# A change to a kernel

A Trainium2 kernel in raw Bass. Each change is traced through the code before it is run; then its result is given, and at the end why.

## The inputs

From the reference program:

~~~python
kernel_name = 'mk_perceiver_d1_seqx_r8_0be8db'
~~~

The reference program's inputs, by name, type and shape:

~~~text
x: float32 [1, 64, 512]
ctx_4096: float32 [1, 6272, 512]
L0_xattn_Wq: float32 [512, 4096]
L0_xattn_bq: float32 [4096]
L0_xattn_Wkv: float32 [512, 2048]
L0_xattn_bkv: float32 [2048]
L0_xattn_Wo: float32 [4096, 512]
L0_xattn_bo: float32 [512]
L0_attn_codes_attn: int32 [4, 512, 512]
L0_attn_scales_attn: float32 [4, 512, 8]
L0_attn_codes_gu: int32 [2, 1792, 512]
L0_attn_scales_gu: float32 [2, 1792, 8]
L0_attn_codes_down: int32 [512, 1792]
L0_attn_scales_down: float32 [512, 28]
L0_attn_lora_A_h: float32 [6, 16, 512]
L0_attn_lora_A_down: float32 [16, 1792]
L0_attn_lora_B_attn: float32 [4, 512, 16]
L0_attn_lora_B_gu: float32 [2, 1792, 16]
L0_attn_lora_B_down: float32 [512, 16]
L0_ffn_W_base: float32 [512, 512]
L0_ffn_b_base: float32 [512]
L0_ffn_enc0: float32 [32, 512]
L0_ffn_enc1: float32 [8, 512]
L0_ffn_coefs0: float32 [3, 512, 32]
L0_ffn_coefs1: float32 [3, 512, 8]
L0_ffn_mask0: bool [3, 512, 32]
L0_ffn_mask1: bool [3, 512, 8]
~~~

## The kernel

This version passes the check below. Parts that the changes do not touch are left out, as marked.

~~~python
from contextlib import ExitStack
import numpy as np
import concourse.bass as bass
from concourse import mybir
ALU = mybir.AluOpType
ACT = mybir.ActivationFunctionType
AX_X = mybir.AxisListType.X
F32 = mybir.dt.float32
F32R = mybir.dt.float32r
I32 = mybir.dt.int32
U16 = mybir.dt.uint16
U8 = mybir.dt.uint8
BF16 = mybir.dt.bfloat16
P = 128
HID = 512
KT = HID // P
TOK = 64
KEYS = 6272
D = 128
NKV = 8
G = 4
NH = NKV * G
ROWS = G * TOK
RT = ROWS // P
CT = 7
CHUNK = CT * P
NCH = KEYS // CHUNK
HALF = CHUNK // 2
SCALE = float(1.0 / np.sqrt(D))
# ... lines 30 to 51 left out
PIECE = CHUNK // 4
PIECES = KT * (CHUNK // PIECE)
# ... lines 54 to 60 left out
def wait_apart(eng, sem, value, passed):
    eng.wait_ge(sem, value)
    eng.sem_inc(passed, 1)
def perceiver_block(nc, x, ctx_t, wq, bq, wkv, bk, bv, wo, bo, codes, scales, lora_a, lora_a_down, lora_b,
                    lora_b_down, w_base, b_base, enc, coefs, mask, fourier, ident_in, out):
    with ExitStack() as top:
        def sem(name):
            return top.enter_context(nc.semaphore(name))
        where = {}
        def sb(stack, name, shape, dt):
            handle = stack.enter_context(nc.sbuf_tensor(name, shape, dt))
            where[name] = nc.sbuf_base - 4 * int(np.prod(shape[1:]))
# ... lines 73 to 76 left out
        ident = sb(top, "ident", [P, P], F32)
        acc = sb(top, "acc", [P, NKV, RT, D], F32)
        denom = sb(top, "denom", [P, NKV, RT], F32)
        mins = sb(top, "mins", [P, NKV, RT, 4], F32)
        bv_sb = sb(top, "bv_sb", [P, NKV], F32)
        phase1 = ExitStack()
        wkv_hi = sb(phase1, "wkv_hi", [P, KT, 2 * NKV * D], F32R)
        wkv_lo = sb(phase1, "wkv_lo", [P, KT, 2 * NKV * D], F32R)
        q_hi = sb(phase1, "q_hi", [P, NKV, ROWS], F32R)
        q_lo = sb(phase1, "q_lo", [P, NKV, ROWS], F32R)
        bk_sb = sb(phase1, "bk_sb", [P, NKV], F32)
        even_hi = sb(phase1, "ctx_even_hi", [P, KT, CHUNK], F32R)
        even_lo = sb(phase1, "ctx_even_lo", [P, KT, CHUNK], F32R)
        whole(nc, ctx_t, x, wq, bq, wkv, bk, bv, codes, scales, weights, wo, bo, lora_a, lora_a_down, lora_b, lora_b_down,
              w_base, b_base, enc, coefs, mask, fourier, ident_in, out, ident, acc, denom, mins, bk_sb, bv_sb, wkv_hi,
              wkv_lo, q_hi, q_lo, even_hi, even_lo, where, sem, sb, psum)
        phase1.close()
def whole(nc, ctx_t, x, wq, bq, wkv, bk, bv, codes, scales, weights, wo, bo, lora_a, lora_a_down, lora_b, lora_b_down,
          w_base, b_base, enc, coefs, mask, fourier, ident_in, out, ident, acc, denom, mins, bk_sb, bv_sb, wkv_hi,
          wkv_lo, q_hi, q_lo, even_hi, even_lo, where, sem, sb, psum):
    with ExitStack() as st:
        ctx_st = sb(st, "ctx_st", [P, PIECE], F32)
        ctx_hi = [even_hi, sb(st, "ctx_odd_hi", [P, KT, CHUNK], F32R)]
        ctx_lo = [even_lo, sb(st, "ctx_odd_lo", [P, KT, CHUNK], F32R)]
        v_hi = sb(st, "v_hi", [P, CT, 2 * D], F32R)
        v_lo = sb(st, "v_lo", [P, CT, 2 * D], F32R)
        k_hi = sb(st, "k_hi", [P, CHUNK], F32R)
        k_lo = sb(st, "k_lo", [P, CHUNK], F32R)
        probs = sb(st, "probs", [P, RT, CHUNK], F32)
        pt_hi = sb(st, "pt_hi", [P, CT, ROWS], F32R)
        pt_lo = sb(st, "pt_lo", [P, CT, ROWS], F32R)
        o_t = sb(st, "o_t", [P, ROWS], F32)
        small = sb(st, "drop_and_offsets", [P, RT + 4], F32)
        drop, offsets = small[:, 0:RT], small[:, RT:RT + 4]
        alpha = sb(st, "alpha", [P, 4, RT], F32)
        rowsum = sb(st, "rowsum", [P, 4, RT], F32)
        scale = sb(st, "scale", [P, TW], F32)
        code = sb(st, "code", [P, TW], I32)
        code16 = sb(st, "code16", [P, TW], BF16)
        slots = sb(st, "slots", [P, 7, TW], F32)
        p_kv = psum(st, "p_kv", [P, 2, 512])
        p_s = psum(st, "p_s", [P, 2, 512])
        p_t = psum(st, "p_t", [P, 2, 512])
        p_o = psum(st, "p_o", [P, 512])
        p_ot = psum(st, "p_ot", [P, 512])
        ctx_in, ctx_rounded, ctx_split = sem("ctx_in"), sem("ctx_rounded"), sem("ctx_split")
        kv_psum, kv_rounded, kv_split = sem("kv_psum"), sem("kv_rounded"), sem("kv_split")
        scores_psum, scores_out = sem("scores_psum"), sem("scores_out")
        stat_step, max_ready = sem("stat_step"), sem("max_ready")
        alpha_ready, exp_ready, denom_scaled = sem("alpha_ready"), sem("exp_ready"), sem("denom_scaled")
        pt_psum, pt_rounded, pt_split = sem("pt_psum"), sem("pt_rounded"), sem("pt_split")
        o_psum, o_out, ot_psum, ot_added = sem("o_psum"), sem("o_out"), sem("ot_psum"), sem("ot_added")
        code_in, scale_in = sem("code_in"), sem("scale_in")
        code_narrow, offsets_ready = sem("code_narrow"), sem("offsets_ready")
        act_lines, pool_lines, merged, joined = sem("act_lines"), sem("pool_lines"), sem("merged"), sem("joined")
        scaled, weight_out = sem("scaled"), sem("weight_out")
        pool_passed = sem("pool_passed")
        NB = NCH * NKV
        KV_USES = CT + 4
        ACT_LINES = ((1, 1), (2, 2), (4, 4), (5, 5))
        def v_use(s, h, t):
            return 2 + KV_USES * (4 * s + h // 2) + t
        def k_use(s, h, c):
            return 2 + KV_USES * (4 * s + h // 2) + CT + 2 * (h % 2) + c
        def v_bank(h, t):
            return (h // 2 + t) % 2
# ... lines 143 to 149 left out
        GU_FIRST = ATT_TILES
        GU_PAIRS = GU_COLS // 2
        GU_STEPS = GU_PAIRS + 1
        LAST = GU_COLS - 1
        UPPER = slice(TOK, 2 * TOK)
        LOWER = slice(0, TOK)
        FOUR = range(WO_SLOTS + 3 * KT // 2, WO_SLOTS + 3 * KT // 2 + KT // 2)
        AHEAD = ((0, 3), (3, 6), (6, 9), (9, 12), (12, 14), (14, 16), (16, 18), (18, 22))
        SUMMED = range(WO_SLOTS, WO_SLOTS + 3 * KT // 2)
        LAST_I = NB - 1
        def over(name, shape, place, skip=0):
            return nc.alloc_sbuf_tensor_at(name, shape, F32, offset=where[place] + skip)
        wkv_raw = over("wkv_raw", [P, KT, 2 * NKV * D], "wkv_lo")
        ctx_raw = over("ctx_raw", [P, KT, CHUNK], "ctx_even_lo")
        wq_sb = [over(f"wq_{name}", [P, KT, TW], f"ctx_odd_{name}", 5 * CHUNK) for name in ("hi", "lo")]
        bq_sb = over("bq_sb", [P, NH], "ctx_odd_lo", 5 * CHUNK + 4 * KT * TW)
        xt = over("xt", [P, KT, TOK], "acc", 4 * 4 * ROWS)
        q_f = over("q_f", [P, ROWS], "acc", 5 * 4 * ROWS)
        q_part = over("q_part", [P, TW // 2], "acc", 6 * 4 * ROWS)
        x_in_sb = over("x_in_sb", [TOK, HID], "probs")
        xhat = over("xhat0", [TOK, HID], "probs", 4 * HID)
        stats0 = over("stats0", [TOK, 6], "probs", 8 * HID)
        mv0 = over("mv0", [TOK, 4], "probs", 8 * HID + 32)
        co = over("co", [P, KT, NEXP, RR], "ctx_odd_hi", RING_ODD * 2 * TW * 4)
        cm = over("cm", [P, KT, NEXP, RR], "ctx_odd_hi", RING_ODD * 2 * TW * 4 + 4 * TW)
        ws = over("ws", [P, KT, RR], "ctx_odd_hi", RING_ODD * 2 * TW * 4)
        mk = nc.alloc_sbuf_tensor_at("mk", [P, KT, NEXP, RR], U8, offset=where["ctx_st"] + 384)
        ring_odd = over("ring_odd", [P, RING_ODD, 2, TW], "ctx_odd_hi")
        extra = over("extra_tiles", [P, EXTRA, TW], "ctx_odd_hi", RING_ODD * 2 * TW * 4)
        ring_hi = over("ring_hi", [P, KT, 2 * NKV * D], "wkv_hi")
        ring_lo = over("ring_lo", [P, KT, 2 * NKV * D], "wkv_lo")
        def place_in_turn(place, tensors):
            got, skip = [], 0
            for name, shape in tensors:
                got.append(over(name, shape, place, skip))
                skip += -(-4 * int(np.prod(shape[1:])) // 32) * 32
            return got
        row = [P, TW // 2]
        turned_rows = [P, KT, TOK]
        ot, qkv_sum, x_sb, bo_sb, x_bo, la, lb_qkv, lb_o, e_o = place_in_turn("ctx_even_hi", (
            ("ot", [P, NKV, ROWS]), ("qkv_sum", [P, KT, TW]), ("x_sb", row), ("bo_sb", row), ("x_bo", row),
            ("la", [P, KT, 7 * RANK]), ("lb_qkv", [3 * RANK, HID]), ("lb_o", [3 * 32 + RANK, HID]), ("e_o", [3 * 32 + RANK, TOK])))
        lb_gu, lad, en, e_f, e_qkv = place_in_turn("q_hi", (
            ("lb_gu", [RANK, 2, FFN]), ("lad", [P, FT, RANK]), ("en", [P, KT, RR]), ("e_f", [P, TOK]),
            ("e_qkv", [3 * RANK, TOK])))
        xa, av, zt, means = place_in_turn("k_hi", (
# ... lines 196 to 199 left out
        gate, ht = place_in_turn("pt_hi", (("gate", [P, 2, 5, 2 * P]), ("ht", [P, FT, TOK])))
        bb_sb, lb_d, e_d, w_four, z2t = place_in_turn("probs", (
            ("bb_sb", row), ("lb_d", [3 * 32 + RANK, HID]), ("e_d", [3 * 32 + RANK, TOK]), ("w_four", row), ("z2t", turned_rows)))
        e_small, = place_in_turn("o_t", (("e_small", [RANK, 4, TOK]),))
        stats, mv, spare, row_sums, two_idents = place_in_turn("ctx_st", (
            ("stats", [P, 2, 2, 6]), ("mv", [P, 2, 4]), ("spare", [P, 8]), ("row_sums", [P, 2]),
            ("two_idents", [P, TOK])))
        pb = [p_kv[:, 0], p_kv[:, 1], p_s[:, 0], p_s[:, 1], p_t[:, 0], p_t[:, 1], p_o[:], p_ot[:]]
        WO_BANK, TURN_BANK, RANK_BANK, QKV_BANK, DOWN_BANK = 2, 3, 4, 5, 7
        GU_BANKS = (5, 6, 2)
        w_in = [sem(f"w_in{i}") for i in range(WB)]
        w_used, small_in, late_in = sem("w_used"), sem("small_in"), sem("late_in")
        rows_in, gated_in = sem("rows_in"), sem("gated_in")
        x_in, ident_in_sb, vecs_in, coef_in = sem("x_in"), sem("ident_in_sb"), sem("vecs_in"), sem("coef_in")
        ln_step, var_ready, std_ready, xhat_ready = sem("ln_step0"), sem("var_ready0"), sem("std_ready0"), sem("xhat_ready0")
        xt_psum, xt_ready = sem("xt_psum0"), sem("xt_ready0")
        wq_in = [sem(f"wq_in{i}") for i in range(2)]
        q_psum, q_out, q_turned, q_biased = sem("q_psum"), sem("q_out"), sem("q_turned"), sem("q_biased")
        q_rounded, q_split = sem("q_rounded"), sem("q_split")
        first_in = [sem(f"first_in{k}") for k in range(KT)]
        first_rounded, first_split = sem("first_rounded"), sem("first_split")
        wkv_in = [sem(f"wkv_in{w}") for w in range(NKV + 1)]
        wkv_rounded, wkv_split, cleared = sem("wkv_rounded"), sem("wkv_split"), sem("cleared")
        masked, summed = sem("masked"), sem("summed")
        denom_summed, inverted, divided = sem("denom_summed"), sem("inverted"), sem("divided")
        attn_turned, attn_t = sem("attn_turned"), sem("attn_t")
        HALF_COLS = [slice(i * TW // 2, (i + 1) * TW // 2) for i in range(2)]
        HALVES = (LOWER, UPPER)
        rows = [(bo_sb[HALVES[i], :], bo[HALF_COLS[i]].partition_broadcast(TOK)) for i in range(2)]
        rows += [(x_sb[HALVES[i], :], x[:, HALF_COLS[i]]) for i in range(2)]
        smalls = [(la[:, :, 0:5 * RANK], lora_a[:, :, 0:5 * RANK]),
                  (la[:, :, 6 * RANK:7 * RANK], lora_a[:, :, 5 * RANK:6 * RANK]), (lb_qkv[:], lora_b[0:3 * RANK, 0:HID])]
        smalls += [(lb_o[32 * i:32 * i + RANK, :], lora_b[3 * RANK:4 * RANK, 0:HID]) for i in range(4)]
        gateds = [(lb_gu[:, 0, :], lora_b[4 * RANK:5 * RANK, :]), (lb_gu[:, 1, :], lora_b[5 * RANK:6 * RANK, :]),
                  (lad[:], lora_a_down), (en[:], enc)]
        late = [(lb_d[32 * i:32 * i + RANK, :], lora_b_down) for i in range(4)]
        late += [(bb_sb[HALVES[i], :], b_base[HALF_COLS[i]].partition_broadcast(TOK)) for i in range(2)]
        names = {}
        def tile_quarters(n):
            m = n % WB
            if m < RING_ODD:
                return ring_odd[:, m].rearrange("p t (b c) -> p (t b) c", b=2)
            pair, which = divmod(m - RING_ODD, 4)
            slab = ring_hi if which % 2 == 0 else ring_lo
            first = (which // 2 * NKV + 2 * pair) * D
            return slab[:, :, first:first + 2 * D]
        def tile_of(n, j):
            return tile_quarters(n)[:, 2 * j:2 * j + 2]
        def as_quarters(bank):
# ... lines 249 to 264 left out
        def wkv_piece(slab, w):
            if w == 0 or w == SECOND_KEY:
                return slab[:, :, (w // NKV) * D:(w // NKV + 1) * D]
            first = (w % 2 * NKV + w // 2 * 2) * D
            return slab[:, :, first:first + 2 * D]
# ... lines 270 to 276 left out
        def step(name):
            if name not in names:
                names[name] = sem(name)
# ... lines 280 to 282 left out
        def _(sp):
            def load_ctx(s, piece, first=False):
                if not first:
                    sp.wait_ge(ctx_split, PIECES * (s - 1) + piece)
                k, q = piece // 4, piece % 4
                sp.dma_start(ctx_st[:], ctx_t[s, k, :, q * PIECE:(q + 1) * PIECE]).then_inc(ctx_in, 16)
            def codes_of(n, first=False):
                if not first:
                    sp.wait_ge(code_narrow, n)
                sp.dma_start(code[:], codes[n]).then_inc(code_in, 16)
            def scales_of(n, first=False):
                if not first:
                    sp.wait_ge(scaled, n)
                for b in range(2):
                    sp.dma_start(scale[b * QBLK:(b + 1) * QBLK, :],
                                 scales[n, b].partition_broadcast(QBLK)).then_inc(scale_in, 16)
            def load_slot(n):
                if n >= WB:
                    old = n - WB
                    if old in SUMMED:
                        sp.wait_ge(step("qkv_summed"), max(1, old - SUMMED[0] - KT + 1))
                    else:
                        sp.wait_ge(w_used, old + 1 if old < SUMMED[0] else old + 1 - len(SUMMED))
                if WO_SLOTS <= n < SLOTS and n not in FOUR:
                    sp.wait_ge(weight_out, 16 * (tile_number(n, 1) + 1))
                for j in range(2):
                    sp.dma_start(tile_of(n, j), as_quarters(tile_source(n, j))).then_inc(w_in[n % WB], 16)
            def tile_out(n):
                sp.wait_ge(scaled, n + 1)
                sp.dma_start(weights[n], slots[:, 3, :]).then_inc(weight_out, 16)
            def ring_slots(h):
                first, end = AHEAD[h]
                freed = (end - 1 - RING_ODD) // 4
                if freed < 0:
                    sp.wait_ge(kv_psum, k_use(NCH - 2, NKV - 2, 1) + 1)
                else:
                    sp.wait_ge(kv_psum, k_use(NCH - 1, 2 * freed, 1) + 1)
                for n in range(first, end):
                    load_slot(n)
            def load_wq(h):
                if h >= 2:
                    sp.wait_ge(q_psum, h - 1)
                sp.dma_start(wq_sb[h % 2][:], wq[:, :, h * TW:(h + 1) * TW]).then_inc(wq_in[h % 2], 16)
            def load_wkv(w):
                sp.dma_start(wkv_piece(wkv_raw, w), wkv_piece(wkv, w)).then_inc(wkv_in[w], 16)
            sp.dma_start(x_in_sb[:], x).then_inc(x_in, 16)
            sp.dma_start(ctx_raw[:, 0], ctx_t[0, 0]).then_inc(first_in[0], 16)
            sp.dma_start(ident[:], ident_in).then_inc(ident_in_sb, 16)
            sp.dma_start(ctx_raw[:, 2], ctx_t[0, 2]).then_inc(first_in[2], 16)
            load_wq(0)
            load_wkv(1)
            load_wq(1)
            codes_of(0, True)
            scales_of(0, True)
            load_wq(2)
            for w in range(2, 4):
                load_wkv(w)
            codes_of(1)
            def chunk(s, last):
                piece = 0
                for pair in range(NKV // 2):
                    n = NKV * s + 2 * pair
                    start = n == 0
                    def load(q):
                        if not last and q < PAIR_PIECES[pair]:
                            load_ctx(s + 1, piece + q, start and q == 0)
                    end = last and pair == NKV // 2 - 1
                    if start:
                        load_wq(3)
                    load(0)
                    codes_of(n + 2)
                    if start:
                        load_wq(4)
                    load(1)
                    if start:
# ... lines 358 to 366 left out
                    if last and pair == 0:
                        for dst, src in ((co, coefs), (mk, mask)):
                            sp.dma_start(dst[:], src).then_inc(coef_in, 16)
# ... lines 370 to 379 left out
                    if end:
                        ring_slots(2 * pair + 1)
                        for dst, src in rows:
                            sp.dma_start(dst, src).then_inc(rows_in, 16)
                        sp.wait_ge(step("lb_o_cleared"), 1)
                        for dst, src in smalls:
                            sp.dma_start(dst, src).then_inc(small_in, 16)
                        sp.wait_ge(scores_psum, 4 * NB)
                        for dst, src in gateds:
                            sp.dma_start(dst, src).then_inc(gated_in, 16)
# ... lines 390 to 401 left out
            sp.wait_ge(pt_psum, 4 * NB)
            for slot in range(WB + 6, SLOTS):
                load_slot(slot)
            sp.wait_ge(step("lb_d_cleared"), 1)
            for dst, src in late:
                sp.dma_start(dst, src).then_inc(late_in, 16)
            for slot in range(SLOTS, ITEMS):
                load_slot(slot)
            sp.wait_ge(step("final"), 1)
            sp.dma_start(out[:, HALF_COLS[0]], res[LOWER, :]).then_inc(step("stored"), 16)
            sp.wait_ge(step("stored"), 32)
        @block.gpsimd
        def _(pool):
            def split_ctx(s, piece, half):
# ... lines 416 to 418 left out
                nc.gpsimd.tensor_tensor(ctx_lo[half][:, k, keys], ctx_st[:], ctx_hi[half][:, k, keys].bitcast(F32),
                                        ALU.subtract).then_inc(ctx_split, 1)
# ... lines 421 to 426 left out
            def line(j, slot):
                nc.gpsimd.tensor_scalar(slots[:, slot, :], code16[:], LINES[j][0], LINES[j][1], ALU.mult,
                                        ALU.add).then_inc(pool_lines, 1)
# ... lines 430 to 441 left out
            def join(n):
                wait_apart(pool, merged, 6 * n + 6, pool_passed)
                nc.gpsimd.tensor_tensor(slots[:, 0, :], slots[:, 0, :], slots[:, 4, :], ALU.subtract).then_inc(joined, 1)
# ... lines 445 to 452 left out
                nc.gpsimd.tensor_tensor(place, slots[:, 0, :], scale[:], ALU.mult).then_inc(scaled, 1)
            def sum_coefs():
                wait_apart(pool, coef_in, 32, pool_passed)
                nc.gpsimd.tensor_copy(cm[:], mk[:]).then_inc(masked, 1)
                wait_apart(pool, masked, 1, pool_passed)
                nc.gpsimd.tensor_tensor(cm[:], cm[:], co[:], ALU.mult).then_inc(masked, 1)
                wait_apart(pool, masked, 2, pool_passed)
                nc.gpsimd.tensor_tensor(ws[:], cm[:, :, 0, :], cm[:, :, 1, :], ALU.add).then_inc(masked, 1)
                wait_apart(pool, masked, 3, pool_passed)
                nc.gpsimd.tensor_tensor(ws[:], ws[:], cm[:, :, 2, :], ALU.add).then_inc(summed, 1)
            def add_rowsum(i, h):
                wait_apart(pool, alpha_ready, i + 1, pool_passed)
                nc.gpsimd.tensor_tensor(denom[:, h, :], denom[:, h, :], alpha[:, h % 4, :], ALU.mult).then_inc(
                    denom_scaled, 1)
                wait_apart(pool, denom_scaled, i + 1, pool_passed)
                wait_apart(pool, exp_ready, 2 * i + 2, pool_passed)
                nc.gpsimd.tensor_tensor(denom[:, h, :], denom[:, h, :], rowsum[:, h % 4, :], ALU.add).then_inc(
                    denom_summed, 1)
            for k, (j, _) in enumerate(ACT_LINES):
                m = nc.gpsimd.memset(offsets[:, k:k + 1], LINES[j][1])
            m.then_inc(offsets_ready, 1)
            nc.gpsimd.memset(mins[:], HIGHEST)
            nc.gpsimd.memset(denom[:], 0.0)
            nc.gpsimd.memset(acc[:, 0:NKV // 2], 0.0).then_inc(cleared, 1)
            for dst, src in ((bq_sb, bq), (bk_sb, bk), (bv_sb, bv)):
                pool.dma_start(dst[:], src).then_inc(vecs_in, 16)
            narrow(0, True)
            first_lines(0, True)
            def chunk(s, par, last):
                piece = 0
                for pair in range(NKV // 2):
                    n = NKV * s + 2 * pair
                    def split(q):
                        if not last and q < PAIR_PIECES[pair]:
                            split_ctx(s + 1, piece + q, 1 - par)
                    if s == 0 and pair == 1:
                        wait_apart(pool, q_split, NKV, pool_passed)
                        nc.gpsimd.memset(acc[:, NKV // 2:NKV], 0.0).then_inc(cleared, 1)
                    if last and pair == 1:
                        sum_coefs()
                    end = last and pair == NKV // 2 - 1
                    last_line(n)
                    narrow(n + 1)
                    split(0)
                    add_rowsum(n, 2 * pair)
                    join(n)
                    first_lines(n + 1)
                    split(1)
                    split(2)
# ... lines 502 to 505 left out
                    if end:
# ... lines 507 to 509 left out
                        nc.gpsimd.tensor_tensor(x_bo[:], x_sb[:], bo_sb[:], ALU.add).then_inc(step("x_bo"), 1)
                        nc.gpsimd.memset(la[:, :, 5 * RANK:6 * RANK], 0.0).then_inc(step("la_apart"), 1)
                        nc.gpsimd.tensor_tensor(two_idents[:], ident[:, 0:TOK], ident[:, TOK:P], ALU.add).then_inc(
# ... lines 513 to 534 left out
            join(NB + 1)
        @block.tensor
        def _(pe):
            def project_keys(bank, half, h, c, k):
                cols = slice(h * D, (h + 1) * D)
                keys = slice(c * HALF, (c + 1) * HALF)
                m = split_matmuls(nc, p_kv[:, bank, 0:HALF], wkv_hi[:, k, cols], wkv_lo[:, k, cols],
                                  ctx_hi[half][:, k, keys], ctx_lo[half][:, k, keys],
                                  start=(k == 0), stop=(k == KT - 1))
                if k == KT - 1:
                    m.then_inc(kv_psum, 1)
            def static_first(i):
                return isinstance(i, int) and i == 0
            def turn_output(i):
                pe.wait_ge(o_out, i + 1)
                if not static_first(i):
                    pe.wait_ge(ot_added, i)
                for r in range(RT):
                    m = nc.tensor.transpose(p_ot[:, r * D:(r + 1) * D], o_t[:, r * P:(r + 1) * P], ident[:])
                m.then_inc(ot_psum, 1)
            def turn_probs(i, c, skip):
                if c == 0:
                    pe.wait_ge(exp_ready, 2 * i + 2)
                if not skip:
                    pe.wait_ge(pt_split, 4 * i + c - 1)
                for t in range(2 * c, min(2 * c + 2, CT)):
                    for r in range(RT):
                        col = (t % 2) * ROWS + r * P
                        m = nc.tensor.transpose(p_t[:, c % 2, col:col + P], probs[:, r, t * P:(t + 1) * P], ident[:])
                m.then_inc(pt_psum, 1)
            def query_product(h):
                pe.wait_ge(wq_in[h % 2], 16 * (h // 2 + 1))
                if h >= 1:
                    pe.wait_ge(q_out, h)
                for k in range(KT):
                    for i in range(2):
                        m = nc.tensor.matmul(p_o[HALVES[i], 0:TW // 2], xt[:, k], wq_sb[h % 2][:, k, HALF_COLS[i]],
                                             start=(k == 0), stop=(k == KT - 1))
                m.then_inc(q_psum, 1)
            def query_turn(h):
                pe.wait_ge(q_out, h + 1)
                if h >= 1:
                    pe.wait_ge(q_biased, h)
                for k in range(2):
                    m = nc.tensor.transpose(p_ot[:, ROWS + k * P:ROWS + (k + 1) * P], q_part[:, k * D:(k + 1) * D], ident[:])
                m.then_inc(q_turned, 1)
            def scores(i, h, kuse, static):
                if i < NKV:
                    pe.wait_ge(q_split, h + 1)
                for c in range(2):
                    pe.wait_ge(kv_split, kuse + c + 1)
                    for r in range(RT):
# ... lines 587 to 593 left out
            def values(s, h, half, queries={}):
                if s == 0:
                    pe.wait_ge(wkv_split, wkv_turn(h + 1) + 1)
                for t in range(CT):
# ... lines 598 to 602 left out
                    cols = slice((NKV + h) * D, (NKV + h + 2) * D)
                    for k in range(KT):
                        keys = slice(t * P, (t + 1) * P)
                        m = split_matmuls(nc, p_kv[:, v_bank(h, t), 0:2 * D], ctx_hi[half][:, k, keys],
                                          ctx_lo[half][:, k, keys], wkv_hi[:, k, cols], wkv_lo[:, k, cols],
                                          start=(k == 0), stop=(k == KT - 1))
                    m.then_inc(kv_psum, 1)
            def prev_values(s, h):
# ... lines 611 to 615 left out
                if static_first(i):
# ... lines 617 to 619 left out
                d = slice((hp % 2) * D, (hp % 2 + 1) * D)
                for t in range(CT):
                    m = split_matmuls(nc, p_o[:, 0:ROWS], v_hi[:, t, d], v_lo[:, t, d], pt_hi[:, t], pt_lo[:, t],
# ... lines 623 to 642 left out
            def turn(src, dst):
                for k in range(2):
                    m = nc.tensor.transpose(dst[:, k * P:(k + 1) * P], src[:, k * P:(k + 1) * P], ident[:])
# ... lines 646 to 651 left out
            def swap_moments(n):
                pe.wait_ge(step("moments"), n + 1)
                for i in range(2):
                    m = nc.tensor.matmul(pb[TURN_BANK][HALVES[i], 3 * P:3 * P + 6], ident[:, HALVES[1 - i]],
# ... lines 656 to 662 left out
            def turn_attention(h):
# ... lines 664 to 666 left out
                for r in range(RT):
                    m = nc.tensor.transpose(pb[h % 2][:, r * P:(r + 1) * P], acc[:, h, r, :], ident[:])
# ... lines 669 to 736 left out
                turn_probs(i, 2, False)
                turn_probs(i, 3, False)
                if i == 1:
                    query_turn(7)
            pe.wait_ge(cleared, 1)
            for _ in range(8):
                nc.tensor.matmul(p_t[:, 0, 0:2 * P], acc[:, 0, 0, :], acc[:, 0, :, :].rearrange("p r d -> p (r d)"),
                                 start=True, stop=True)
            pe.wait_ge(wkv_split, 1)
            for k in range(KT):
                for c in range(2):
                    pe.wait_ge(first_split, FIRST_DONE[k][c])
                    project_keys(k_bank(NKV - 1, c), 0, 0, c, k)
                if k == 0:
                    pe.wait_ge(ident_in_sb, 16)
                    pe.wait_ge(xhat_ready, 1)
                    for kx in range(KT):
                        t = nc.tensor.transpose(p_ot[:, kx * TOK:(kx + 1) * TOK], xhat[:, kx * P:(kx + 1) * P],
                                                ident[0:TOK, 0:TOK])
                    t.then_inc(xt_psum, 1)
            pe.wait_ge(xt_ready, 1)
            query_product(0)
            query_turn(0)
            for h in range(NKV):
                block_work(0, h, 0, True, False)
            for s2 in range(0, NCH // 2 - 1):
                for h in range(NKV):
                    block_work(2 * s2 + 1, h, 1, False, False)
                for h in range(NKV):
                    block_work(2 * s2 + 2, h, 0, False, False)
            for h in range(NKV):
                block_work(NCH - 2, h, 1, False, False)
            for h in range(NKV):
                block_work(NCH - 1, h, 0, False, True)
            def fold(k):
                slot = FOUR[k // 2]
                pe.wait_ge(w_in[slot % WB], 32 * (slot // WB + 1))
                for i in range(2):
                    m = nc.tensor.matmul(pb[DOWN_BANK][i * TOK:i * TOK + RR, 0:TW // 2], ws[:, k, :],
                                         tile_of(slot, k % 2)[:, i], start=(k == 0), stop=(k == KT - 1))
                return m
            turn_attention(5)
            turn_attention(6)
            prev_values(NCH, 0)
            project_out(5, 0)
            turn_output(NB - 1)
# ... lines 783 to 805 left out
            for k in range(KT):
                i = k // 2
                nc.tensor.matmul(wo_psum[HALVES[i], k % 2 * P:(k % 2 + 1) * P], zts[k], ident[:], start=(k % 2 == 0),
# ... lines 809 to 828 left out
            def turn_gated(c):
# ... lines 830 to 832 left out
                for j in range(2 if c < GU_PAIRS else 1):
                    m = nc.tensor.transpose(pb[c % 2][:, j * P:(j + 1) * P], gate[:, c % 2, 4, j * P:(j + 1) * P],
                                            ident[:])
                m.then_inc(step("h_turned"), 1)
            def gated_pair(c):
# ... lines 838 to 843 left out
                for j in range(2):
                    for i in range(2):
                        col = (2 * c + i) * 2 * P
                        m = nc.tensor.matmul(bank[HALVES[i], j * 2 * P:(j + 1) * 2 * P], e_small[:, 1 + j],
                                             lb_gu[:, j, col:col + 2 * P], start=False, stop=(j == 1))
                m.then_inc(step("gu_psum"), 1)
            def gated_last():
# ... lines 851 to 861 left out
                for j in range(2):
                    for i in range(2):
                        col = LAST * 2 * P + i * P
                        m = nc.tensor.matmul(bank[HALVES[i], j * P:(j + 1) * P], e_small[:, 1 + j],
                                             lb_gu[:, j, col:col + P], start=False, stop=(j == 1))
# ... lines 867 to 915 left out
        def _(act):
# ... lines 917 to 921 left out
            def round_values(s, h, t):
                round_kv(v_use(s, h, t), v_hi[:, t], p_kv[:, v_bank(h, t), 0:2 * D])
            def round_probs(i, c):
                act.wait_ge(pt_psum, 4 * i + c + 1)
                n = min(2, CT - 2 * c)
                nc.scalar.activation(pt_hi[:, 2 * c:2 * c + n, :].rearrange("p t q -> p (t q)"),
                                     p_t[:, c % 2, 0:n * ROWS], ACT.Copy).then_inc(pt_rounded, 1)
            def output_out(i):
                act.wait_ge(o_psum, i + 1)
                nc.scalar.activation(o_t[:], p_o[:, 0:ROWS], ACT.Copy).then_inc(o_out, 1)
# ... lines 932 to 947 left out
            def load_table(function, place):
                nc.scalar.activation(spare[:, place:place + 1], ident[:, 0:1], function)
# ... lines 950 to 952 left out
            def divide(h):
                act.wait_ge(inverted, h + 1)
                act.wait_ge(ot_added, (NCH - 1) * NKV + h + 1)
                for r in range(RT):
# ... lines 957 to 963 left out
            def round_first(k, c, n):
                act.wait_ge(first_in[k], 16)
                keys = slice(c * HALF, (c + n) * HALF)
                nc.scalar.activation(even_hi[:, k, keys], ctx_raw[:, k, keys], ACT.Copy).then_inc(first_rounded, 1)
            def round_wkv(w):
                act.wait_ge(wkv_in[w], 16)
                nc.scalar.activation(wkv_piece(wkv_hi, w), wkv_piece(wkv_raw, w), ACT.Copy).then_inc(wkv_rounded, 1)
            def block_work(s, h, half, first, last):
# ... lines 972 to 978 left out
                for r in range(RT):
                    nc.scalar.activation(probs[:, r, :], probs[:, r, :], ACT.Exp, bias=mins[:, h, r, now:now + 1],
# ... lines 981 to 1080 left out
        def _(dve):
            def split_kv(use, dst, src, hi, bias=None):
                dve.wait_ge(kv_rounded, use + 1)
                if bias is None:
                    nc.vector.tensor_tensor(dst, src, hi.bitcast(F32), ALU.subtract).then_inc(kv_split, 1)
                else:
                    nc.vector.scalar_tensor_tensor(dst, src, bias, hi.bitcast(F32), ALU.add,
                                                   ALU.subtract).then_inc(kv_split, 1)
# ... lines 1089 to 1091 left out
            def split_probs(i, c):
                dve.wait_ge(pt_rounded, 4 * i + c + 1)
                n = min(2, CT - 2 * c)
                nc.vector.tensor_tensor(pt_lo[:, 2 * c:2 * c + n, :].rearrange("p t q -> p (t q)"),
                                        p_t[:, c % 2, 0:n * ROWS],
                                        pt_hi[:, 2 * c:2 * c + n, :].rearrange("p t q -> p (t q)").bitcast(F32),
                                        ALU.subtract).then_inc(pt_split, 1)
            def add_output(i, h):
# ... lines 1100 to 1102 left out
                for r in range(RT):
                    m = nc.vector.scalar_tensor_tensor(acc[:, h, r, :], acc[:, h, r, :], alpha[:, par, r:r + 1],
                                                       p_ot[:, r * D:(r + 1) * D], ALU.mult, ALU.add)
                m.then_inc(ot_added, 1)
            def score_stats(i, h, half):
                now = 0 if half else 3
                for c in range(2):
                    for r in range(RT):
                        bank = p_s[:, r, 0:HALF] if c == 0 else p_kv[:, k_bank((h - 1) % NKV, r), 0:HALF]
                        dve.wait_ge(scores_psum, 4 * i + 2 * c + r + 1)
                        nc.vector.tensor_scalar(probs[:, r, c * HALF:(c + 1) * HALF], bank, -SCALE, None,
                                                ALU.mult, ALU.min,
                                                accum_out=mins[:, h, r, 1 + c:2 + c]).then_inc(scores_out, 1)
                dve.wait_ge(scores_out, 4 * i + 4)
                nc.vector.tensor_reduce(mins[:, h, :, now], mins[:, h, :, half:half + 3],
                                        AX_X, ALU.min).then_inc(stat_step, 1)
                dve.wait_ge(stat_step, i + 1)
                nc.vector.tensor_tensor(drop, mins[:, h, :, now], mins[:, h, :, 3 - now], ALU.subtract).then_inc(
# ... lines 1121 to 1149 left out
            def attention_t(h):
                dve.wait_ge(attn_turned, h + 1)
                nc.vector.tensor_scalar(ot[:, h, :], pb[h % 2][:, 0:ROWS], bv_sb[:, h:h + 1], None,
                                        ALU.add).then_inc(attn_t, 1)
# ... lines 1154 to 1156 left out
            def sum_q_k(n):
# ... lines 1158 to 1160 left out
                nc.vector.tensor_tensor(sum_quarters(n), tile_quarters(q), tile_quarters(k),
                                        ALU.add).then_inc(step("q_k_summed"), 1)
            def sum_v(n):
# ... lines 1164 to 1167 left out
                nc.vector.tensor_tensor(dst, dst, tile_quarters(p), ALU.add).then_inc(step("qkv_summed"), 1)
            def sum_rows(n, dst, bank, other):
                nc.vector.scalar_tensor_tensor(dst[:], bank[:, 0:TW // 2], 1.0, other[:], ALU.mult, ALU.add,
                                               accum_out=row_sums[:, n:n + 1]).then_inc(step("rows"), 1)
            def center(n, rows, dst, name):
# ... lines 1173 to 1175 left out
                nc.vector.tensor_scalar(means[:], pb[RANK_BANK][:, 2 * P:2 * P + TOK], 1.0 / HID, None,
                                        ALU.mult).then_inc(step("mean"), 1)
                dve.wait_ge(step("mean"), n + 1)
                dve.wait_ge(step("turned"), TURNS.index(name) + 1)
                nc.vector.tensor_tensor(dst[:], pb[TURN_BANK][:, 0:KT * TOK].rearrange("p (k t) -> p k t", k=KT),
                                        means[:].unsqueeze(1).broadcast_to([P, KT, TOK]),
                                        ALU.subtract).then_inc(step("copied"), 1)
            def spread(n):
# ... lines 1184 to 1188 left out
                nc.vector.tensor_scalar(mv[:, n, 2:3], mv[:, n, 1:2], EPS, None, ALU.add).then_inc(step("variance"), 1)
# ... lines 1190 to 1196 left out
            def finish_query(h):
# ... lines 1198 to 1200 left out
                for i in range(2):
                    m = nc.vector.tensor_tensor(q_f[:, i * P:(i + 1) * P].rearrange("p (k t) -> p k t", k=2),
                                                p_ot[:, ROWS:2 * ROWS].rearrange("p (k i t) -> p k i t", k=2, i=2)[:, :, i],
                                                bq_sb[:, G * h + 2 * i:G * h + 2 * i + 2].unsqueeze(2).broadcast_to(
                                                    [P, 2, TOK]), ALU.add)
# ... lines 1206 to 1209 left out
                nc.vector.tensor_tensor(q_lo[:, h], q_f[:], q_hi[:, h].bitcast(F32), ALU.subtract).then_inc(q_split, 1)
            def split_first(part, k, c, n):
                dve.wait_ge(first_rounded, part + 1)
                keys = slice(c * HALF, (c + n) * HALF)
                nc.vector.tensor_tensor(even_lo[:, k, keys], ctx_raw[:, k, keys], even_hi[:, k, keys].bitcast(F32),
                                        ALU.subtract).then_inc(first_split, 1)
            def split_wkv(w):
                dve.wait_ge(wkv_rounded, wkv_turn(w) + 1)
                nc.vector.tensor_tensor(wkv_piece(wkv_lo, w), wkv_piece(wkv_raw, w), wkv_piece(wkv_hi, w).bitcast(F32),
                                        ALU.subtract).then_inc(wkv_split, 1)
            def block_work(s, h, half, first, last):
# ... lines 1221 to 1247 left out
                if h % 2 == 0:
                    for t in range(CT):
                        split_kv(v_use(s, h, t), v_lo[:, t], p_kv[:, v_bank(h, t), 0:2 * D], v_hi[:, t])
# ... lines 1251 to 1281 left out
            dve.wait_ge(x_in, 16)
            nc.vector.bn_stats(stats0[:], x_in_sb[:]).then_inc(ln_step, 1)
            dve.wait_ge(ln_step, 1)
            nc.vector.bn_aggr(mv0[:, 0:2], stats0[:]).then_inc(ln_step, 1)
            dve.wait_ge(ln_step, 2)
            nc.vector.tensor_scalar(mv0[:, 2:3], mv0[:, 1:2], EPS, None, ALU.add).then_inc(var_ready, 1)
            split_wkv(0)
            dve.wait_ge(std_ready, 1)
            nc.vector.reciprocal(mv0[:, 2:3], mv0[:, 3:4]).then_inc(ln_step, 1)
            dve.wait_ge(ln_step, 3)
            nc.vector.tensor_scalar(xhat[:], x_in_sb[:], mv0[:, 0:1], mv0[:, 2:3], ALU.subtract,
                                    ALU.mult).then_inc(xhat_ready, 1)
            for part, (k, c, n) in enumerate(FIRST_PARTS):
                split_first(part, k, c, n)
                if part == 2:
                    dve.wait_ge(xt_psum, 1)
                    nc.vector.tensor_copy(xt[:], p_ot[:, 0:KT * TOK].rearrange("p (k t) -> p k t", k=KT)).then_inc(
                        xt_ready, 1)
            dve.wait_ge(vecs_in, 48)
            for c in range(2):
                split_keys(c, k_bank(NKV - 1, c), 0, c)
            finish_query(0)
            split_wkv(1)
            dve.wait_ge(cleared, 1)
            for h in range(NKV):
                block_work(0, h, 0, True, False)
            for s2 in range(0, NCH // 2 - 1):
                for h in range(NKV):
                    block_work(2 * s2 + 1, h, 1, False, False)
                for h in range(NKV):
                    block_work(2 * s2 + 2, h, 0, False, False)
            for h in range(NKV):
                block_work(NCH - 2, h, 1, False, False)
            for h in range(NKV):
                block_work(NCH - 1, h, 0, False, True)
            attention_t(5)
            attention_t(6)
            sum_q_k(0)
            sum_q_k(1)
            add_output(NB - 1, NKV - 1)
            invert(NKV - 1)
            sum_v(0)
            attention_t(7)
            sum_v(1)
            dve.wait_ge(step("x_bo"), 1)
            dve.wait_ge(w_used, WO_SLOTS)
# ... lines 1328 to 1336 left out
            nc.vector.tensor_scalar(av[:], pb[QKV_BANK][:, 0:TW // 2], 1.0 / 3.0, None, ALU.mult).then_inc(step("av"), 1)
# ... lines 1338 to 1345 left out
            nc.vector.tensor_scalar(y[:], pb[WO_BANK][:, 0:TW // 2], mv[:, 0, 2:3], None, ALU.mult).then_inc(step("y"), 1)
# ... lines 1347 to 1353 left out
            nc.vector.tensor_tensor(y_xa[:], y[:], xa[:], ALU.add).then_inc(step("y_plus_xa"), 1)
# ... lines 1355 to 1366 left out
            for c in range(GU_STEPS):
# ... lines 1368 to 1370 left out
                nc.vector.tensor_scalar(gate[:, c % 2, 1, 0:w], gate[:, c % 2, 0, 0:w], 1.0, None, ALU.add).then_inc(
# ... lines 1372 to 1375 left out
                nc.vector.tensor_tensor(gate[:, c % 2, 3, 0:w], gate[:, c % 2, 2, 0:w], bank[:, 0:w],
                                        ALU.mult).then_inc(step("silu"), 1)
# ... lines 1378 to 1380 left out
                nc.vector.tensor_tensor(gate[:, c % 2, 4, 0:w], gate[:, c % 2, 3, 0:w], bank[:, w:2 * w],
                                        ALU.mult).then_inc(step("h_ready"), 1)
# ... lines 1383 to 1401 left out
            nc.vector.tensor_tensor(sums[:], xb[:], bb_sb[:], ALU.add).then_inc(step("with_bb"), 1)
# ... lines 1403 to 1406 left out
            nc.vector.scalar_tensor_tensor(res[:], pb[WO_BANK][:, 0:TW // 2], mv[:, 1, 2:3], sums[:], ALU.mult,
                                           ALU.add).then_inc(step("final"), 1)
# ... lines 1409 to 1417 left out
def kernel(**inputs):
# ... lines 1419 to 1436 left out
    for m in range(4):
        lb[m * RANK:(m + 1) * RANK, 0:HID] = a["L0_attn_lora_B_attn"][m].T
# ... lines 1439 to 1442 left out
    laid = {
        "x": a["x"].reshape(TOK, HID),
        "ctx_t": a["ctx_4096"].reshape(NCH, CHUNK, KT, P).transpose(0, 2, 3, 1),
        "wq": k_tiles(a["L0_xattn_Wq"]),
        "bq": a["L0_xattn_bq"].reshape(NH, D).T,
        "wkv": k_tiles(a["L0_xattn_Wkv"]),
        "bk": a["L0_xattn_bkv"][:NKV * D].reshape(NKV, D).T,
        "bv": a["L0_xattn_bkv"][NKV * D:].reshape(NKV, D).T,
        "wo": a["L0_xattn_Wo"].reshape(NH, D, HID),
# ... lines 1452 to 1454 left out
        "lora_a": k_tiles(a["L0_attn_lora_A_h"].reshape(6 * RANK, HID).T),
# ... lines 1456 to 1463 left out
        "fourier": k_tiles(fourier_matrix(HID)),
        "ident": _np.eye(P, dtype=_np.float32),
# ... lines 1466 to 1472 left out
    args.append(nc.dram_tensor("out_x", (TOK, HID), _mybir.dt.float32, kind="ExternalOutput").ap())
    perceiver_block(nc, *args)
    r = _run(nc, [arrays], core_ids=[0])
    return r.results[0]["out_x"].reshape(1, TOK, HID)
~~~

## The check

Each version is built for the chip and then run in the instruction-level simulator with its race detector on. The run must end, and the outputs must be finite and agree with the reference within bounds. A version can fail by a data race, a semaphore race, a deadlock, NaN or inf, wrong values, a read of memory that it has not written, or a refusal by the build. The simulator fills memory that was never written with NaN and refuses most reads of bytes that still belong to an earlier tile.

## Change 1, to the kernel above

~~~diff
--- before.py
+++ after.py
@@ -106,6 +106,8 @@
         pt_hi = sb(st, "pt_hi", [P, CT, ROWS], F32R)
         pt_lo = sb(st, "pt_lo", [P, CT, ROWS], F32R)
         o_t = sb(st, "o_t", [P, ROWS], F32)
+        probs_r = nc.alloc_sbuf_tensor_at("probs_r", [P, RT, CHUNK], F32R, offset=where["probs"])
+        ident_r = nc.alloc_sbuf_tensor_at("ident_r", [P, P], F32R, offset=where["ident"])
         small = sb(st, "drop_and_offsets", [P, RT + 4], F32)
         drop, offsets = small[:, 0:RT], small[:, RT:RT + 4]
         alpha = sb(st, "alpha", [P, 4, RT], F32)
@@ -117,6 +119,7 @@
         p_kv = psum(st, "p_kv", [P, 2, 512])
         p_s = psum(st, "p_s", [P, 2, 512])
         p_t = psum(st, "p_t", [P, 2, 512])
+        p_t_r = p_t[:].bitcast(F32R)
         p_o = psum(st, "p_o", [P, 512])
         p_ot = psum(st, "p_ot", [P, 512])
         ctx_in, ctx_rounded, ctx_split = sem("ctx_in"), sem("ctx_rounded"), sem("ctx_split")
@@ -560,7 +563,7 @@
                 for t in range(2 * c, min(2 * c + 2, CT)):
                     for r in range(RT):
                         col = (t % 2) * ROWS + r * P
-                        m = nc.tensor.transpose(p_t[:, c % 2, col:col + P], probs[:, r, t * P:(t + 1) * P], ident[:])
+                        m = nc.tensor.transpose(p_t_r[:, c % 2, col:col + P], probs_r[:, r, t * P:(t + 1) * P], ident_r[:])
                 m.then_inc(pt_psum, 1)
             def query_product(h):
                 pe.wait_ge(wq_in[h % 2], 16 * (h // 2 + 1))
~~~

### Trace

1. The diff, hunk by hunk. Hunk one adds `probs_r`, an F32R tensor of [P, RT, CHUNK] at `where["probs"]`, and `ident_r`, an F32R tensor of [P, P] at `where["ident"]`. Hunk two adds `p_t_r`, an F32R bitcast of both `p_t` banks. Hunk three makes `turn_probs` write `p_t_r`, read `probs_r`, and use `ident_r`. No semaphore, count or loop bound changes.

2. Are the addresses right? `where[name] = nc.sbuf_base - 4 * int(np.prod(shape[1:]))` runs inside `sb` for each tensor. `ident` comes from `sb(top, ...)`: 128 × 4 = 512 bytes per partition. `probs` comes from `sb(st, ...)`: RT is 256/128 = 2 and CHUNK is 896, so 7168 bytes. Both aliases have exactly those extents and 4-byte elements, so index [r, t*P] names the same bytes as before. `where` reaches `whole` as an argument, and both entries exist before the new lines.

3. Does placing the aliases early disturb later allocations? Previously every `alloc_sbuf_tensor_at` in print came after all the `sb` calls. Now `small`, `alpha`, `rowsum`, `scale`, `code`, `code16` and `slots` follow two of them. The places later used by `over` in print are `wkv_lo`, `ctx_even_*`, `ctx_odd_*`, `acc`, `probs`, `k_hi`, `q_hi`, `pt_hi`, `o_t`, `ctx_st` and `wkv_hi`, all recorded before the new lines. A call at a fixed offset asks for no fresh space, so growth should be nil.

4. Index run of `turn_probs`. For c = 0, t is 0 and 1 and r is 0 and 1; col is 0, 128, 256, 384, so the last slice ends at 512, the bank's end. For c = 1 and c = 2, the banks are 1 and 0 with the same columns. For c = 3, t is 6 only, giving columns 0 to 255 of bank 1. `p_t[:].bitcast(F32R)` keeps shape [P, 2, 512], since both dtypes have four bytes. Each output stays in one bank.

5. Ordering. The writer of `probs` is ScalarE's Exp, and PE waits `exp_ready >= 2 * i + 2` at c = 0. For i = 0 that is 2; a middle i = 27 gives 56; the last, i = 55, gives 112. The bank reuse wait `pt_split >= 4 * i + c - 1` is untouched, as is `m.then_inc(pt_psum, 1)`. PE completes matmuls in order, so that increment covers all transposes of the call. A faster transpose cannot pass these waits.

6. Who writes the bytes under the new names? No printed line writes `probs_r` or `ident_r`. The bytes are written through `probs` by Exp, and through `ident` by `sp.dma_start(ident[:], ident_in)`. PE waits `ident_in_sb >= 16` before its first transpose, which precedes every `turn_probs`. By address the memory is therefore initialised and ordered. A check that goes by tensor name could still object to an F32R operand without an F32R producer, and the Trainium skill does not say whether one exists.

7. Is the instruction legal? Data and identity are both F32R, and so is the output. The Trainium skill's PSUM page says that a TensorE transpose writes its input dtype uncast, so an F32R output matches. Its half-word pairing hazard concerns only 1- and 2-byte elements. The output has unit step and starts at columns that are multiples of 128.

8. Is precision lost? `round_probs` writes `pt_hi` as an F32R copy of `p_t`, and `split_probs` forms `pt_lo = p_t - pt_hi`. If the transpose reduced the data to F32R, `pt_lo` would become zero and the probabilities would keep only the rounded part. The output is stated to be uncast, and a transpose moves data rather than accumulating products, so the full fp32 bits should survive. The readers use the F32 view of `p_t`, which has equal width. Whether the F32R input path itself rounds in transpose mode is not stated. If it did, `rowsum` would still come from unrounded values, leaving a small relative error.

9. Do accumulation bits matter? The warm-up matmuls write `p_t[:, 0, 0:2 * P]` with `start=True`, and nothing accumulates in `p_t` across `turn_probs`. The 4-byte transpose has the same footprint as before. ScalarE and VectorE reads remain behind `pt_psum` and `pt_rounded`.

10. Weighing. Addresses, ranges and waits all close. The riskiest new access is PE's read of `probs_r`, ordered by `pe.wait_ge(exp_ready, 2 * i + 2)` and carried exactly if transposes move bits uncast. What remains is a possible build refusal of an unrounded F32R operand, then wrong values from input rounding. Neither is certain on the printed lines. The forecast is a pass, held with moderate confidence.

Verdict before the run: it passes the check (chance of passing: 62 in 100).

### Result

The version read memory that it had not written, or went out of bounds.

~~~text
RuntimeError: Attempt to read data for sbuf tensor ident_r_50 (id: 30) accessed memory that's potentially conflicting with
  - ident (line 71, 
~~~

## Trying a fix

The simulator refuses a read through `ident_r_50` (id 30) because the bytes may still belong to `ident`; line 71 is the `nc.sbuf_tensor` call in `sb`, and the message is cut after it. `sp.dma_start(ident[:], ident_in)` writes those bytes as `ident`. The change allocates a second tensor, `ident_r`, at that offset, never writes it, and reads it in `turn_probs`. Step 6 saw that no line writes it, but let the shared address suffice. `probs_r` is likewise never written: Exp writes `probs`. The new allocation `ident_r` set the fault off. One repair is F32R operands that keep the written tensors' identity. Bitcasting the access patterns at the one transpose supplies this without new writes; `hi.bitcast(F32)` already does the reverse.

~~~diff
--- before.py
+++ after.py
@@ -107,6 +107,4 @@
         pt_lo = sb(st, "pt_lo", [P, CT, ROWS], F32R)
         o_t = sb(st, "o_t", [P, ROWS], F32)
-        probs_r = nc.alloc_sbuf_tensor_at("probs_r", [P, RT, CHUNK], F32R, offset=where["probs"])
-        ident_r = nc.alloc_sbuf_tensor_at("ident_r", [P, P], F32R, offset=where["ident"])
         small = sb(st, "drop_and_offsets", [P, RT + 4], F32)
         drop, offsets = small[:, 0:RT], small[:, RT:RT + 4]
@@ -564,5 +562,6 @@
                     for r in range(RT):
                         col = (t % 2) * ROWS + r * P
-                        m = nc.tensor.transpose(p_t_r[:, c % 2, col:col + P], probs_r[:, r, t * P:(t + 1) * P], ident_r[:])
+                        m = nc.tensor.transpose(p_t_r[:, c % 2, col:col + P],
+                                                probs[:, r, t * P:(t + 1) * P].bitcast(F32R), ident[:].bitcast(F32R))
                 m.then_inc(pt_psum, 1)
             def query_product(h):
~~~

Both operands now belong to the tensors that the DMA and Exp wrote, so the ownership refusal should go, and `exp_ready` and `ident_in_sb` still order the reads. Space, counts and banks are unchanged. The new risk is that the F32 producers become visible behind F32R operands: the build may demand rounded producers, which the separate names could have hidden. Rounding inside the transpose is a smaller risk. A pass is about as likely as not. Chance of passing: 54 in 100.

The patched version was refused by the build.

~~~text
DOES NOT COMPILE: [INTERNAL_ERROR] [NCC_INLA001] Unhandled exception with message: === BIR verification failed ===
Reason: Instruction output is consumed by FP32r matmult I-3493 but is not rounded to FP32r
Instruction: I-112
Opcode: DMACopy
Instruction Source: (DMACopy: I-112)Source Kernel "kernel:"File "kernel.py",line 331
Output index: 0
Argument AP:
Access Pattern: [[128,128],[1,128]]
Offset: 0
Memory Location: {ident}@SB<0,16512>(128x512)#Internal DebugInfo: <ident||[128, 128]>
[cut]
~~~

### A second try, on top of the first

The ownership refusal is gone; the first patch fell short because its bitcasts exposed a second fault that the unwritten aliases had hidden. The build says that DMACopy I-112, line 331, writes `ident` unrounded while FP32r matmult I-3493 consumes it; the message is cut. `sp.dma_start(ident[:], ident_in)` only copies F32 bytes. Exp has the same slip on `probs`. One repair is to give both operands F32R producers. The printed tensors sum to 212832 bytes; `ident` starts at 16512, so 229344 of 229376 bytes are taken, assuming a TW of 512, and no second identity fits. So VectorE rounds the landed identity in place, other readers take its F32 view, and Exp writes `probs_r`, which `turn_probs` reads.

~~~diff
--- before.py
+++ after.py
@@ -75,5 +75,5 @@
             return stack.enter_context(nc.psum_tensor(name, shape, F32))
         weights = nc.dram_tensor("expanded_weights", [NT - EXTRA, P, TW], F32).ap()
-        ident = sb(top, "ident", [P, P], F32)
+        ident = sb(top, "ident", [P, P], F32R)
         acc = sb(top, "acc", [P, NKV, RT, D], F32)
         denom = sb(top, "denom", [P, NKV, RT], F32)
@@ -107,4 +107,8 @@
         pt_lo = sb(st, "pt_lo", [P, CT, ROWS], F32R)
         o_t = sb(st, "o_t", [P, ROWS], F32)
+        probs_r = nc.alloc_sbuf_tensor_at("probs_r", [P, RT, CHUNK], F32R, offset=where["probs"])
+        ident_raw = nc.alloc_sbuf_tensor_at("ident_raw", [P, P], F32, offset=where["ident"])
+        ident_r = ident
+        ident = ident_r[:].bitcast(F32)
         small = sb(st, "drop_and_offsets", [P, RT + 4], F32)
         drop, offsets = small[:, 0:RT], small[:, RT:RT + 4]
@@ -329,5 +333,5 @@
             sp.dma_start(x_in_sb[:], x).then_inc(x_in, 16)
             sp.dma_start(ctx_raw[:, 0], ctx_t[0, 0]).then_inc(first_in[0], 16)
-            sp.dma_start(ident[:], ident_in).then_inc(ident_in_sb, 16)
+            sp.dma_start(ident_raw[:], ident_in).then_inc(ident_in_sb, 16)
             sp.dma_start(ctx_raw[:, 2], ctx_t[0, 2]).then_inc(first_in[2], 16)
             load_wq(0)
@@ -562,6 +566,5 @@
                     for r in range(RT):
                         col = (t % 2) * ROWS + r * P
-                        m = nc.tensor.transpose(p_t_r[:, c % 2, col:col + P],
-                                                probs[:, r, t * P:(t + 1) * P].bitcast(F32R), ident[:].bitcast(F32R))
+                        m = nc.tensor.transpose(p_t_r[:, c % 2, col:col + P], probs_r[:, r, t * P:(t + 1) * P], ident_r[:])
                 m.then_inc(pt_psum, 1)
             def query_product(h):
@@ -751,5 +754,5 @@
                     project_keys(k_bank(NKV - 1, c), 0, 0, c, k)
                 if k == 0:
-                    pe.wait_ge(ident_in_sb, 16)
+                    pe.wait_ge(step("ident_rounded"), 1)
                     pe.wait_ge(xhat_ready, 1)
                     for kx in range(KT):
@@ -980,5 +983,5 @@
                 nc.scalar.activation(alpha[:, par, :], drop, ACT.Exp).then_inc(alpha_ready, 1)
                 for r in range(RT):
-                    nc.scalar.activation(probs[:, r, :], probs[:, r, :], ACT.Exp, bias=mins[:, h, r, now:now + 1],
+                    nc.scalar.activation(probs_r[:, r, :], probs[:, r, :], ACT.Exp, bias=mins[:, h, r, now:now + 1],
                                          scale=-1.0, accum_out=rowsum[:, par, r:r + 1]).then_inc(exp_ready, 1)
                     if r == 0 and h % 2 == 0:
@@ -1294,4 +1297,6 @@
             nc.vector.tensor_scalar(xhat[:], x_in_sb[:], mv0[:, 0:1], mv0[:, 2:3], ALU.subtract,
                                     ALU.mult).then_inc(xhat_ready, 1)
+            dve.wait_ge(ident_in_sb, 16)
+            nc.vector.tensor_scalar(ident_r[:], ident_raw[:], 1.0, None, ALU.mult).then_inc(step("ident_rounded"), 1)
             for part, (k, c, n) in enumerate(FIRST_PARTS):
                 split_first(part, k, c, n)
~~~

Every F32R transpose operand now has an F32R engine write under the name that is read, and no SBUF is added. PE waits for the rounded identity before its first transpose; zeros and ones round exactly. The main risk is accuracy: Exp now rounds the probabilities, so `pt_lo` carries almost nothing, while `rowsum` likely sums unrounded values. A left-out early reader of `ident`, or one more semaphore, could also fail. The error should average out over many keys. Chance of passing: 60 in 100.

The patched version passed the check.

The run confirms that the ownership refusal and the unrounded operands are both cured with the F32R transpose kept; the patched version was not run on a chip. The values stayed within bounds, so the accuracy risk was not met. Given up are unrounded probabilities: `split_probs` likely now writes little but zeros. That `rowsum` sums unrounded values was not tested; the Trainium skill's page "ScalarE activation tables: per-element evaluation and per-set limits" says that the accumulator adds the fp32 results. The first try ended at the build, so it did not show that the ownership refusal was gone. The printed tensors sum to 212824 bytes; the figure 212832 counts the 24 bytes of `small` as 32, and a second identity does not fit either way. No hunk was tested alone.

## Why change 1 failed

The check's statement decides the first fault: most reads of bytes that still belong to an earlier tile are refused, whatever the wait. Before the change, the transpose read its operands under the names that were written.

The second rule comes from the build: a DMA from a kernel input that it sees feeding an F32R matmul must round. The F32 transpose asked for none.

For the ownership conflict only the checker objects: a chip would read the same initialised, ordered bytes.

The trace in hindsight. Step 6 stopped short. It saw that no printed line writes the new names, and its sentence "By address the memory is therefore initialised and ordered" is true, but it took a check by name to ask only for an F32R producer, although the stated check refuses most reads of bytes that still belong to an earlier tile. Step 10 went wrong: its list of what remains leaves that refusal out, and it named PE's read of `probs_r` as the riskiest new access, while the run was refused at the identity.

Both steps did suspect an objection to an F32R operand without a rounded producer, which step 10 placed in the build. That did not stop the changed version, whose aliases had no writer at all, but it stopped the first try, where the F32 writers came into view. For that try the suspicion was sound: Exp writes `probs` as F32, and a DMA fills `ident` as F32.

The printed code showed both habits. The overlay `ctx_raw` is filled by its own `sp.dma_start(ctx_raw[:, 0], ctx_t[0, 0])` before it is read, and the F32R operands `even_hi` and `even_lo` are written by engine instructions into F32R tensors. The new aliases had neither.

Step 8 left open whether an F32R input is rounded in transpose mode. The patched version does not answer that, because Exp already rounds what the transpose reads.

Steps 2 and 5 hold in their arithmetic: 512 and 7168 bytes, and waits of 2, 56 and 112. They settle extent and order, not ownership.

To carry over. When a change adds a tensor with `alloc_sbuf_tensor_at` over a live one, look for a write under the new name before its first read; for most reads, equal addresses and a correct wait do not satisfy this simulator's ownership check. For an F32R matmul operand written by a DMA from a kernel input or by an activation such as Exp, see also that the write rounds to F32R: a bitcast of such F32 bytes does not satisfy the build.
